# A change to a kernel

A Trainium2 kernel in Tile for eight cores. Each change is traced through the code before it is run; then its result is given, and at the end why.

## The inputs

From the reference program:

~~~python
kernel_name = 'mk_conv_preact_d1_conv_nchw256_61aab5'
_drawn_inputs = setup_float32
def setup_float32(seed: int = 0):
    np.random.seed(seed)
    _w = jnp.asarray
    def _rec_inputs():
        import jax
        import jax.numpy as jnp
        _gk = jax.random.key(0)
        x = -0.0002928 + 1 * jax.random.normal(jax.random.fold_in(_gk, 1), (4, 256, 64, 64), jnp.float32)
        return x
    x = _rec_inputs()
    def _L0_conv_setup():
        import jax, jax.numpy as jnp
        import numpy as np
        B, C, H, W = (4, 256, 64, 64)
        CQ = C // 4
        key = jax.random.key(0)
        k1, k2, k3, k4, k5 = jax.random.split(key, 5)
        x = jax.random.normal(k1, (B, C, H, W), dtype=jnp.float32)
        Wq = jax.random.normal(k2, (CQ, C), dtype=jnp.float32) * (1.0 / np.sqrt(C))
        Wk = jax.random.normal(k3, (CQ, C), dtype=jnp.float32) * (1.0 / np.sqrt(C))
        Wv = jax.random.normal(k4, (C, C), dtype=jnp.float32) * (1.0 / np.sqrt(C))
        gamma = jax.random.normal(k5, (1,), dtype=jnp.float32)
        return {'x': x, 'Wq': Wq, 'Wk': Wk, 'Wv': Wv, 'gamma': gamma}
    _L0_conv_all = _L0_conv_setup()
    _L0_conv_in = {k: v for k, v in _L0_conv_all.items() if k in ('Wq', 'Wk', 'Wv', 'gamma', )}
    del _L0_conv_all
    return {
        "x": x,
        "L0_conv_Wq": _L0_conv_in["Wq"],
        "L0_conv_Wk": _L0_conv_in["Wk"],
        "L0_conv_Wv": _L0_conv_in["Wv"],
        "L0_conv_gamma": _L0_conv_in["gamma"],
    }
def setup_float32(seed=0):
    import zlib
    import numpy as np
    out = dict(_drawn_inputs(seed))
    spreads = {}
    factors = {}
    for name, (base, spread) in spreads.items():
        noise = np.random.default_rng([zlib.crc32(name.encode()), seed]).standard_normal(out[name].shape)
        drawn = base * np.exp(spread * noise) if base else spread * noise
        out[name] = jnp.asarray(drawn.astype(out[name].dtype))
    for name, factor in factors.items():
        out[name] = (out[name] * factor).astype(out[name].dtype)
    return out
def setup_inputs():
    return {k: jnp.asarray(v).astype(jnp.bfloat16) for k, v in setup_float32(0).items()}
~~~

## The kernel

This version passes the check below.

~~~python
import concourse.bass as bass
from concourse import mybir
from concourse.libnrt import PhysicalAddress, get_dma_mask_from_physical, logical_to_physical_core_id
from concourse.kernels.custom_comms.mesh import tile_mesh_allgather_device
from concourse.masks import make_identity
BF16 = mybir.dt.bfloat16
F32 = mybir.dt.float32
ACTF = mybir.ActivationFunctionType
ALU = mybir.AluOpType
ET = mybir.EngineType
C, N, CQ, HALF, W = 256, 4096, 64, 2048, 256
NCH = N // 128
NBLK = HALF // W
NQ = NCH // 4
SHIFT = -30.0
NBN = 4
GROUP = [list(range(8))]
DSCALE, DLIMIT = 2.0 ** -40, 2.0 ** 60
def input_shard_spec():
    return {"x": (("core_a", "core_b"), None, None, None)}
def kernel(tc, ins, outs):
    nc = tc.nc
    x = ins["x"]
    out = outs[0]
    xf = x.rearrange("o (k p) h w -> (o p) k (h w)", p=128)
    outv = out.rearrange("b (k p) h w -> b p k (h w)", p=128)
    pid = nc.sync.partition_id()
    with (
        tc.sbuf_pool(name="big", bufs=1) as big,
        tc.sbuf_pool(name="pp", bufs=3) as ppool,
        tc.sbuf_pool(name="work", bufs=2) as work,
        tc.psum_pool(name="ps", bufs=1) as ps,
    ):
        recv = [big.tile([128, 7, 2, W], BF16, name=f"recv{b}") for b in range(NBLK - 1)]
        outt = [big.tile([128, 2, W], BF16, name=f"outt{b}") for b in range(NBLK - 1)]
        recl = [big.tile([128, 7, W], BF16, name=f"recl{t}") for t in range(2)]
        outl = [big.tile([128, W], BF16, name=f"outl{t}") for t in range(2)]
        xs = big.tile([128, 2, N], BF16, name="xs")
        tres = big.tile([128, 2, HALF], F32, name="tres")
        xT = big.tile([128, NCH, 2, 130], BF16, name="xT")
        f2 = big.tile([128, NCH // 2, 128], BF16, name="f2")
        g2 = big.tile([128, HALF], BF16, name="g2")
        wqk = big.tile([128, C], BF16, name="wqk")
        wv = big.tile([128, 2, C], BF16, name="wv")
        w32 = big.tile([128, 2, 4, CQ], BF16, name="w32")
        wb = big.tile([128, 2, 4, CQ], BF16, name="wb")
        wvb = big.tile([128, 2, C], BF16, name="wvb")
        ident = big.tile([128, 128], BF16, name="ident")
        ones = big.tile([128, 512], BF16, name="ones")
        bd = big.tile([128, 16, 8], F32, name="bd")
        gam = big.tile([128, 1], BF16, name="gam")
        junk = [big.tile([128, 128], F32, name=f"junk{k}") for k in range(2)]
        st = big.tile([128, 2, NBN, 6], F32, name="st")
        mv = big.tile([128, 2, 2], F32, name="mv")
        e2b = big.tile([128, 2, 2], F32, name="e2b")
        nb = big.tile([128, 2], F32, name="nb")
        chk = big.tile([128, NBLK], F32, name="chk")
        okj = big.tile([128, NBLK], F32, name="okj")
        okc = big.tile([128, 1], F32, name="okc")
        every = big.tile([128, 8, 1], F32, name="every")
        ones32 = big.tile([128, 1], F32, name="ones32")
        fsum = big.tile([1, 1], F32, name="fsum")
        bad = big.tile([1, 1], mybir.dt.int32, name="bad")
        e2 = big.tile([128, 2, 2], F32, name="e2")
        gsb = big.tile([128, 2, 2], F32, name="gsb")
        m2 = big.tile([128, 2], F32, name="m2")
        vg = big.tile([128, 2], F32, name="vg")
        a = big.tile([128, 2], F32, name="a")
        ga = big.tile([128, 2], F32, name="ga")
        a1 = big.tile([128, 2], F32, name="a1")
        bb = big.tile([128, 2], F32, name="bb")
        nm = big.tile([128, 2, 3], BF16, name="nm")
        nhalf = big.tile([128, 2], F32, name="nhalf")
        bias = big.tile([128, 2, 3], F32, name="bias")
        gbias = big.tile([128, 1], F32, name="gbias")
        cst = big.tile([128, 2], F32, name="cst")
        moff = nc.sync.snap((pid % 2) * HALF)
        ooff = nc.sync.snap(HALF - (pid % 2) * HALF)
        nc.scalar.dma_start(out=wqk[0:CQ, :], in_=ins["L0_conv_Wq"][:, :])
        nc.scalar.dma_start(out=wqk[CQ:128, :], in_=ins["L0_conv_Wk"][:, :])
        for q in range(8):
            off = (moff if q < 4 else ooff) + (q % 4) * 512
            nc.sync.dma_start(out=xs[:, :, q * 512:(q + 1) * 512], in_=xf[:, :, bass.ds(off, 512)])
        nc.sync.dma_start(out=wv[:], in_=ins["L0_conv_Wv"].rearrange("(t p) c -> p t c", p=128))
        nc.sync.dma_start(out=gam[:], in_=ins["L0_conv_gamma"].rearrange("(o g) -> o g", o=1).to_broadcast([128, 1]))
        nc.vector.memset(ones[:], 1.0)
        make_identity(nc, ident[:])
        nc.vector.memset(xT[:, :, :, 128:129], 1.0)
        nc.gpsimd.memset(bd[:], 1.0 / (8 * N))
        nc.gpsimd.affine_select(out=bd[:], in_=bd[:], compare_op=ALU.is_ge, fill=0.0, base=0,
                                pattern=[[-8, 16], [0, 8]], channel_multiplier=1)
        nc.gpsimd.affine_select(out=bd[:], in_=bd[:], compare_op=ALU.is_ge, fill=0.0, base=7,
                                pattern=[[8, 16], [0, 8]], channel_multiplier=-1)
        nc.gpsimd.memset(nhalf[:], -0.5)
        nc.gpsimd.memset(ones32[:], 1.0)
        with tc.manual_schedule(engines={ET.PE, ET.Activation, ET.DVE}):
            wu = ps.tile([128, 512], F32, name="wu", offset=7 * 2048)
            def warm(n):
                for i in range(n):
                    nc.tensor.matmul(wu[:], ones[:, 0:128], ones[:], start=True, stop=True)
            warm(5)
            tw = ps.tile([128, 2, 128], BF16, name="tw", offset=6 * 2048)
            for k in range(2):
                nc.tensor.transpose(tw[:, k, :], wqk[:, k * 128:(k + 1) * 128], ident[:])
            for k in range(2):
                nc.scalar.copy(w32[:, k, :, :].rearrange("p (h d) c -> p h d c", d=2),
                               tw[:, k, :].rearrange("p (h o c) -> p h o c", h=2, o=1).to_broadcast([128, 2, 2, CQ]))
            G = [ps.tile([128, 129], F32, name=f"G{k}", offset=(4 + k) * 2048) for k in range(2)]
            def gram(q):
                for i in range(4):
                    for k in range(2):
                        ch = 4 * q + i
                        nc.tensor.matmul(G[k][:], xT[:, ch, k, 0:128], xT[:, ch, k, 0:129],
                                         start=(ch == 4 * NBN), stop=(ch == NCH - 1))
            def transposes(q, bank):
                tx = ps.tile([128, 4, 2, 128], BF16, name=f"tx{q}", offset=bank * 2048)
                for i in range(4):
                    for k in range(2):
                        ch = 4 * q + i
                        nc.tensor.transpose(tx[:, i, k, :], xs[:, k, ch * 128:(ch + 1) * 128], ident[:])
                return tx
            def xt_evac(q, tx, i0, i1, eng):
                (nc.scalar.copy if eng == "a" else nc.vector.tensor_copy)(xT[:, 4 * q + i0:4 * q + i1, :, 0:128], tx[:, i0:i1, :, :])
            def stats(q):
                for k in range(2):
                    nc.vector.bn_stats(st[:, k, q, :], xs[:, k, q * 512:(q + 1) * 512])
            tx0 = transposes(0, 0)
            xt_evac(0, tx0, 0, 4, "a")
            stats(0)
            tx1 = transposes(1, 1)
            xt_evac(1, tx1, 0, 4, "a")
            stats(1)
            tx2 = transposes(2, 2)
            xt_evac(2, tx2, 0, 4, "a")
            stats(2)
            stats(3)
            tx4 = transposes(4, 3)
            xt_evac(4, tx4, 0, 4, "a")
            tx5 = transposes(5, 0)
            xt_evac(5, tx5, 0, 4, "v")
            tx6 = transposes(6, 1)
            gram(4)
            xt_evac(6, tx6, 0, 2, "a")
            xt_evac(6, tx6, 2, 4, "v")
            tx7 = transposes(7, 2)
            xt_evac(7, tx7, 0, 2, "a")
            xt_evac(7, tx7, 2, 4, "v")
            gram(5)
            cnt = 512.0 * NBN
            for k in range(2):
                nc.vector.bn_aggr(mv[:, k, :], st[:, k, :, :])
            nc.vector.tensor_mul(e2b[:, :, 1], mv[:, :, 0], mv[:, :, 0])
            nc.vector.tensor_scalar(e2b[:, :, 0], mv[:, :, 0], cnt, None, ALU.mult)
            nc.vector.tensor_add(e2b[:, :, 1], e2b[:, :, 1], mv[:, :, 1])
            nc.vector.tensor_scalar(nb[:], mv[:, :, 0], -cnt / N, None, ALU.mult)
            nc.vector.tensor_scalar(e2b[:, :, 1], e2b[:, :, 1], cnt, None, ALU.mult)
            gram(6)
            gram(7)
            gs = ps.tile([128, 2, 2], F32, name="gs", offset=6 * 2048)
            tx3 = transposes(3, 3)
            nc.tensor.matmul(gs[:], bd[:].rearrange("p g e -> p (g e)"), e2b[:], start=True, stop=False)
            xt_evac(3, tx3, 0, 4, "a")
            for k in range(2):
                nc.vector.scalar_tensor_tensor(junk[k][:], G[k][:, 0:128], 1.0, ident[:], ALU.mult, ALU.mult, accum_out=e2[:, k, 1:2])
                nc.vector.tensor_copy(e2[:, k, 0:1], G[k][:, 128:129])
            nc.tensor.matmul(gs[:], bd[:].rearrange("p g e -> p (g e)"), e2[:], start=False, stop=True)
            warm(7)
            nc.vector.tensor_copy(gsb[:], gs[:])
            nc.vector.tensor_mul(m2[:], gsb[:, :, 0], gsb[:, :, 0])
            nc.vector.scalar_tensor_tensor(vg[:], gsb[:, :, 1], 1e-5, m2[:], ALU.add, ALU.subtract)
            nc.gpsimd.tensor_tensor(a[:], vg[:], nhalf[:], ALU.pow)
            mg = gsb[:, :, 0]
            nc.vector.tensor_scalar(nm[:, :, 0], mg, -1.0, None, ALU.mult)
            nc.vector.scalar_tensor_tensor(nm[:, :, 2], e2[:, :, 0], -1.0 / N, nb[:], ALU.mult, ALU.add)
            nc.vector.scalar_tensor_tensor(nm[:, :, 1], mg, -1.0, nm[:, :, 0], ALU.mult, ALU.subtract)
            for h in range(2):
                for k in range(2):
                    nc.vector.tensor_scalar(wb[:, k, 2 * h:2 * h + 2, :], w32[:, k, 2 * h:2 * h + 2, :], a[:, k:k + 1], None, ALU.mult)
            pj_n = [0]
            def pjtile():
                bank = (4, 5, 6, 7, 5, 4, 6, 6, 7, 6)[pj_n[0]]
                pj_n[0] += 1
                return ps.tile([128, 512], F32, name=f"pj{pj_n[0]}", offset=bank * 2048)
            def mm_f(grp, pj=None, r0=0, r1=4):
                pj = pjtile() if pj is None else pj
                xg = [xs[:, k, grp * 1024:(grp + 1) * 1024].rearrange("p (r j c) -> p r j c", j=2, c=128) for k in range(2)]
                for k in range(2):
                    for j in range(2):
                        nc.tensor.matmul(pj[64 * j:64 * j + 64, r0 * 128:r1 * 128], wb[:, k, j, :], xg[k][:, r0:r1, j, :],
                                         start=(k == 0), stop=(k == 1), skip_group_check=True)
                return pj
            def mm_g(grp, pj=None, c0=0, c1=512):
                pj = pjtile() if pj is None else pj
                for k in range(2):
                    for j in range(2):
                        nc.tensor.matmul(pj[64 * j:64 * j + 64, c0:c1], wb[:, k, 2 + j, :], xs[:, k, grp * 512 + c0:grp * 512 + c1],
                                         start=(k == 0), stop=(k == 1), skip_group_check=True)
                return pj
            def mm_bias(w):
                for j in range(2):
                    for k in range(2):
                        nc.tensor.matmul(bp[64 * j:64 * j + 64, w, :], wb[:, k, 2 * w + j, :], nm[:, k, :], start=(k == 0), stop=(k == 1),
                                         skip_group_check=True)
            def evac(dst, src, b, eng):
                if eng == "a":
                    nc.scalar.activation(dst, src, ACTF.Identity, bias=b)
                else:
                    nc.vector.tensor_scalar(dst, src, b, None, ALU.add)
            def f_cols(grp, lo=0, hi=4):
                return f2[:, 4 * grp + lo:4 * grp + hi, :].rearrange("p r c -> p (r c)")
            def proj_f(grp, eng):
                evac(f_cols(grp), mm_f(grp)[:], bias[:, 0, 2:3], eng)
            def proj_g(grp, eng):
                evac(g2[:, grp * 512:(grp + 1) * 512], mm_g(grp)[:], gbias[:], eng)
            bp = ps.tile([128, 2, 3], F32, name="bp", offset=3 * 2048)
            mm_bias(0)
            pf = mm_f(0, r1=2)
            nc.vector.tensor_copy(bias[:, 0, :], bp[:, 0, :])
            mm_bias(1)
            pg = mm_g(0, c1=W)
            nc.vector.tensor_copy(bias[:, 1, :], bp[:, 1, :])
            nc.vector.tensor_add(gbias[:], bias[:, 1, 0:1], bias[:, 1, 1:2])
            evac(f_cols(0, 0, 2), pf[:, 0:256], bias[:, 0, 2:3], "a")
            evac(g2[:, 0:W], pg[:, 0:W], gbias[:], "v")
            pf1 = mm_f(0, pjtile(), r0=2)
            evac(f_cols(0, 2, 4), pf1[:, 256:512], bias[:, 0, 2:3], "a")
            pf2 = mm_f(1)
            def vconst1():
                tv = ps.tile([128, 2, 2, 128], BF16, name="tv", offset=7 * 2048)
                for k in range(2):
                    for t in range(2):
                        nc.tensor.transpose(tv[:, k, t, :], wv[:, t, k * 128:(k + 1) * 128], ident[:])
                nc.vector.tensor_scalar(ga[:], a[:], gam[:, 0:1], None, ALU.mult)
                nc.vector.tensor_scalar(a1[:], a[:], 1.0, None, ALU.add)
                nc.vector.scalar_tensor_tensor(bb[:], mg, -1.0, a[:], ALU.mult, ALU.mult)
                for k in range(2):
                    nc.vector.tensor_scalar(wvb[:, k, :], tv[:, k, :, :].rearrange("p t c -> p (t c)"), ga[:, k:k + 1], None, ALU.mult)
            def vconst2():
                cp = ps.tile([128, 2, 2], F32, name="cp", offset=6 * 2048)
                for t in range(2):
                    for k in range(2):
                        nc.tensor.matmul(cp[:, t, :], wvb[:, k, t * 128:(t + 1) * 128], nm[:, k, 0:2], start=(k == 0), stop=(k == 1))
                nc.vector.tensor_add(cst[:], cp[:, :, 0], bb[:])
                nc.vector.tensor_add(cst[:], cp[:, :, 1], cst[:])
                for k in range(2):
                    nc.gpsimd.tensor_scalar(tres[:, k, :], xs[:, k, 0:HALF], a1[:, k:k + 1], cst[:, k:k + 1], ALU.mult, ALU.add)
            steps = [(b, q) for b in range(NBLK) for q in range(NQ)]
            ptile = {}
            accs = {}
            tree = {}
            def scores(s):
                b, q = steps[s]
                S = ps.tile([128, 2, 2, W], F32, name=f"S{s}", offset=(s % 2) * 4096)
                for i in range(2):
                    for j in range(2):
                        ch = 4 * q + 2 * i + j
                        nc.tensor.matmul(S[:, j, i, :], f2[64 * j:64 * j + 64, ch // 2, :],
                                         g2[64 * j:64 * j + 64, b * W:(b + 1) * W], start=True, stop=True)
                if s % 2 == 0:
                    ptile[s // 2] = ppool.tile([128, 2, 2, 2, W], BF16, name="P")
                nc.scalar.activation(ptile[s // 2][:, s % 2, :, :, :], S[:], ACTF.Exp, bias=SHIFT)
            def sums(s):
                b, q = steps[s]
                if q % 2 == 0 or (b == NBLK - 1 and q == NQ - 1):
                    return
                P = ptile[s // 2]
                u = work.tile([128, 2, 2, W], BF16, name="u1")
                nc.vector.tensor_add(u[:], P[:, 0, :, :, :], P[:, 1, :, :, :])
                if q % 4 == 1:
                    tree[1] = u
                else:
                    u2 = work.tile([128, 2, 2, W], BF16, name="u2")
                    nc.vector.tensor_add(u2[:], tree[1][:], u[:])
                    if q == 3:
                        tree[2] = u2
                    else:
                        tree[("u4", b)] = fold(tree[2], u2)
            def fold(p, r):
                u3 = work.tile([128, 2, 2, W], BF16, name="u3")
                nc.vector.tensor_add(u3[:], p[:], r[:])
                u4 = work.tile([128, 2, W], BF16, name="u4")
                nc.vector.tensor_add(u4[:], u3[:, 0, :, :], u3[:, 1, :, :])
                u5 = work.tile([128, W], BF16, name="u5")
                nc.vector.tensor_add(u5[:], u4[:, 0, :], u4[:, 1, :])
                return u5
            def pv(s):
                b, q = steps[s]
                if q == 0:
                    accs[b] = [ps.tile([128, 2, W], F32, name=f"acc{b}_{j}", offset=(4 + 2 * (b % 2) + j) * 2048)
                               for j in range(2)]
                P = ptile[s // 2]
                for jj in range(2):
                    for i in range(2):
                        ch = 4 * q + 2 * i + jj
                        for k in range(2):
                            for j in range(2):
                                nc.tensor.matmul(accs[b][j][:, k, :], xT[64 * j:64 * j + 64, ch, k, 0:128],
                                                 P[64 * j:64 * j + 64, s % 2, jj, i, :],
                                                 start=(ch == 0 and k == 0), stop=(ch == NCH - 1), skip_group_check=True)
            def check(b, d, rd):
                j = work.tile([128, W], F32, name="cj")
                nc.vector.scalar_tensor_tensor(j[:, 0:d.shape[1]], d, DSCALE, rd, ALU.mult, ALU.add, accum_out=chk[:, b:b + 1])
            def epilogue1(b):
                ysb = work.tile([128, 2, W], F32, name="ysb")
                nc.scalar.copy(ysb[:], accs[b][1][:])
                y = work.tile([128, 2, W], BF16, name="y")
                nc.vector.tensor_add(y[:], accs[b][0][:], ysb[:])
                return y
            def epilogue2(b, y):
                base = 4 + 2 * (b % 2)
                u4 = tree[("u4", b)]
                rep = ps.tile([128, W], F32, name=f"rep{b}", offset=base * 2048)
                nc.tensor.matmul(rep[:], ones[:, 0:128], u4[:], start=True, stop=True)
                o = ps.tile([128, 2, W], F32, name=f"o{b}", offset=(base + 1) * 2048)
                for t in range(2):
                    for k in range(2):
                        nc.tensor.matmul(o[:, t, :], wvb[:, k, t * 128:(t + 1) * 128], y[:, k, :],
                                         start=(k == 0), stop=(k == 1))
                rd = work.tile([128, 1, W], F32, name="rd")
                nc.vector.reciprocal(rd[:, 0, :], rep[:])
                check(b, rep[:], rd[:, 0, :])
                om = work.tile([128, 2, W], F32, name="om")
                nc.vector.tensor_tensor(om[:], o[:], rd[:].to_broadcast([128, 2, W]), ALU.mult)
                nc.vector.tensor_add(outt[b][:], om[:], tres[:, :, b * W:(b + 1) * W])
            def last_denominator(b):
                P = ptile[(len(steps) - 1) // 2]
                parts = [u[:, jj, i, :] for u in (tree[2], tree[1], P[:, 0], P[:, 1]) for jj in range(2) for i in range(2)]
                dT = ps.tile([128, 2], F32, name="dT", offset=4 * 2048)
                for mt in range(2):
                    for n, p in enumerate(parts):
                        nc.tensor.matmul(dT[:, mt:mt + 1], p[:, mt * 128:(mt + 1) * 128], ones[:, 0:1],
                                         start=(n == 0), stop=(n == len(parts) - 1))
                rd = work.tile([128, 2], F32, name="rdT")
                nc.vector.reciprocal(rd[:], dT[:])
                check(b, dT[:], rd[:])
                nc.vector.tensor_scalar(okj[:], chk[:], DLIMIT, None, ALU.is_lt, ALU.add, accum_out=okc[:])
                dhi = work.tile([128, 2], BF16, name="dhi")
                nc.vector.tensor_copy(dhi[:], rd[:])
                dlo = work.tile([128, 2], F32, name="dlo")
                nc.vector.tensor_sub(dlo[:], rd[:], dhi[:])
                diag = work.tile([128, 2, 2, 128], BF16, name="diag")
                for mt in range(2):
                    nc.vector.tensor_scalar(diag[:, 0, mt, :], ident[:], rd[:, mt:mt + 1], None, ALU.mult)
                    nc.vector.tensor_scalar(diag[:, 1, mt, :], ident[:], dlo[:, mt:mt + 1], None, ALU.mult)
                return diag
            def last_epilogue(b, diag):
                y = work.tile([128, 2, W], BF16, name="y")
                ysb = work.tile([128, 2, W], F32, name="ysb")
                o = [ps.tile([128, W], F32, name=f"ol{t}", offset=t * 2048) for t in range(2)]
                rr = ps.tile([128, 2, 128], F32, name="rr", offset=5 * 2048)
                for h in range(2):
                    nc.tensor.matmul(rr[:], ones[:, 0:128], diag[:, h, :, :], start=(h == 0), stop=(h == 1))
                for k in range(2):
                    nc.scalar.copy(ysb[:, k, :], accs[b][1][:, k, :])
                    nc.vector.tensor_add(y[:, k, :], accs[b][0][:, k, :], ysb[:, k, :])
                rd = work.tile([128, W], F32, name="rdl")
                nc.scalar.copy(rd[:], rr[:].rearrange("p t m -> p (t m)"))
                for k in range(2):
                    for t in range(2):
                        nc.tensor.matmul(o[t][:], wvb[:, k, t * 128:(t + 1) * 128], y[:, k, :], start=(k == 0), stop=(k == 1))
                for t in range(2):
                    om = work.tile([128, W], F32, name="oml")
                    nc.vector.tensor_tensor(om[:], o[t][:], rd[:], ALU.mult)
                    nc.vector.tensor_add(outl[t][:], om[:], tres[:, t, b * W:(b + 1) * W])
            pend = {}
            ns = len(steps)
            scores(0)
            scores(1)
            evac(f_cols(1), pf2[:], bias[:, 0, 2:3], "v")
            pg = mm_g(0, pjtile(), c0=W)
            evac(g2[:, W:512], pg[:, W:512], gbias[:], "v")
            proj_f(2, "v")
            proj_f(3, "v")
            issued = 2
            for s in range(ns):
                b, q = steps[s]
                while issued < min(s + 3, ns):
                    scores(issued)
                    issued += 1
                sums(s)
                if s == ns - 1:
                    rd_last = last_denominator(b)
                pv(s)
                if b == 0 and q == 3:
                    vconst1()
                    proj_g(1, "v")
                if b == 0 and q == 5:
                    vconst2()
                    proj_g(2, "v")
                    proj_g(3, "v")
                if b > 0 and q == 2:
                    epilogue2(b - 1, pend[b - 1])
                if q == NQ - 1 and b < NBLK - 1:
                    pend[b] = epilogue1(b)
            last_epilogue(NBLK - 1, rd_last)
        pieces = [(recv[b][:], outt[b][:], lambda r, b=b: recv[b][:, r, :, :], (0, 1), b) for b in range(NBLK - 1)]
        pieces += [(recl[t][:], outl[t][:], lambda r, t=t: recl[t][:, r, :], (t,), NBLK - 1) for t in range(2)]
        with tc.collective(replica_groups=GROUP, sems=len(pieces) + 1,
                           shared_outs=[p[0] for p in pieces] + [every[:]]) as cc:
            def gather(part, first):
                for arm in tc.SwitchCoreId([ET.Pool, ET.SP], n=256):
                    par = arm.node_id_4 & 1
                    rank = arm.logical % 8
                    base = arm.logical - rank
                    tgt = logical_to_physical_core_id(base, par, trn_type="TRN2")
                    pa = PhysicalAddress.from_phys(tgt)
                    if not rank and first:
                        cc.wait_entry_barrier(synchronizes=[p[0] for p in pieces])
                    def own_store(src, kk, b):
                        cols = slice(b * W, (b + 1) * W)
                        own = outv[0, :, :, cols] if len(kk) == 2 else outv[0, :, kk[0], cols]
                        nc.sync.dma_start(out=own, in_=src)
                    if not rank and not first:
                        for i in part:
                            own_store(pieces[i][1], pieces[i][3], pieces[i][4])
                    for i in part:
                        rall, src, slot, kk, b = pieces[i]
                        if rank:
                            mask = get_dma_mask_from_physical(int(arm) % 128, tgt)
                            cc.remote_dma(slot(rank - 1), src, remote_sem=cc.sems[i],
                                          pid=pa.pnc, routing_id=arm.pa.rid, dma_engine_mask=mask)
                            continue
                        tot = 0
                        for r in range(1, 8):
                            sp = logical_to_physical_core_id(base + r, par, trn_type="TRN2")
                            tot += bin(get_dma_mask_from_physical(sp, tgt)).count("1")
                        if first:
                            own_store(src, kk, b)
                        cc.wait_inc(cc.sems[i], tot, acquire=[rall])
                        for k in kk:
                            got = rall[:, :, k, :] if len(kk) == 2 else rall
                            for h in (1, 0):
                                m0 = h * HALF + b * W
                                nc.sync.dma_start(out=outv[1 - h:4, :, k, m0:m0 + W].rearrange("b p m -> p b m"),
                                                  in_=got[:, 1 - h::2, :])
            gather(range(0, NBLK - 1), True)
            inc = cc.remote_dma_broadcast_einops(every[:], okc[:], remote_sem=cc.sems[len(pieces)], repeat="R p f -> S p R f")
            gather(range(NBLK - 1, NBLK + 1), False)
            cc.wait_inc(cc.sems[len(pieces)], inc, acquire=[every[:]])
        fl = ps.tile([1, 8], F32, name="fl", offset=3 * 2048)
        nc.tensor.matmul(fl[:], ones32[:], every[:].rearrange("p r f -> p (r f)"), start=True, stop=True)
        nc.vector.tensor_reduce(fsum[:], fl[:], mybir.AxisListType.X, ALU.add)
        nc.vector.tensor_scalar(bad[:], fsum[:], 8.0 * 128 * NBLK - 0.5, None, ALU.is_lt)
        any_bad = nc.values_load(bad[0:1, 0:1], min_val=0, max_val=1)
        with tc.If(any_bad > 0):
            with tc.sbuf_pool(name="slow", bufs=1) as slow:
                for b in range(NBLK):
                    cols = slice(b * W, (b + 1) * W)
                    neg = slow.tile([128, 2, 2, 128], BF16, name="neg")
                    for mt in range(2):
                        mx = slow.tile([128, 8], F32, name="mx")
                        for grp in range(4):
                            for j in range(2):
                                ST = ps.tile([128, 512], F32, name=f"ST{grp}{j}{mt}{b}", offset=(grp % 2 * 2 + j) * 2048)
                                nc.tensor.matmul(ST[:], g2[64 * j:64 * j + 64, b * W + mt * 128:b * W + (mt + 1) * 128],
                                                 f2[64 * j:64 * j + 64, 4 * grp:4 * grp + 4, :].rearrange("p r c -> p (r c)"),
                                                 start=True, stop=True)
                                nc.vector.tensor_reduce(mx[:, 2 * grp + j:2 * grp + j + 1], ST[:], mybir.AxisListType.X, ALU.max)
                        top = slow.tile([128, 1], F32, name="top")
                        nc.vector.tensor_reduce(top[:], mx[:], mybir.AxisListType.X, ALU.max)
                        thi = slow.tile([128, 1], BF16, name="thi")
                        nc.vector.tensor_scalar(thi[:], top[:], -1.0, None, ALU.mult)
                        nhi = slow.tile([128, 1], F32, name="nhi")
                        nc.vector.tensor_copy(nhi[:], thi[:])
                        nlo = slow.tile([128, 1], F32, name="nlo")
                        nc.vector.scalar_tensor_tensor(nlo[:], top[:], -1.0, nhi[:], ALU.mult, ALU.subtract)
                        nc.vector.tensor_scalar(neg[:, 0, mt, :], ident[:], nhi[:], None, ALU.mult)
                        nc.vector.tensor_scalar(neg[:, 1, mt, :], ident[:], nlo[:], None, ALU.mult)
                    ya = [ps.tile([128, W], F32, name=f"ya{k}{b}", offset=(4 + k) * 2048) for k in range(2)]
                    da = ps.tile([128, W], F32, name=f"da{b}", offset=6 * 2048)
                    for ch in range(NCH):
                        j = ch % 2
                        first, last = ch == 0, ch == NCH - 1
                        S = ps.tile([128, W], F32, name=f"Sx{ch}{b}", offset=(ch % 4) * 2048)
                        nc.tensor.matmul(S[:], f2[64 * j:64 * j + 64, ch // 2, :], g2[64 * j:64 * j + 64, cols], start=True, stop=False)
                        for h in range(2):
                            nc.tensor.matmul(S[:], ones[:, 0:128], neg[:, h, :, :], start=False, stop=(h == 1))
                        P = slow.tile([128, W], BF16, name=f"Px{ch % 2}")
                        nc.scalar.activation(P[:], S[:], ACTF.Exp)
                        for k in range(2):
                            nc.tensor.matmul(ya[k][:], xT[:, ch, k, 0:128], P[:], start=first, stop=last)
                        nc.tensor.matmul(da[:], ones[:, 0:128], P[:], start=first, stop=last)
                    y = slow.tile([128, 2, W], BF16, name="yx")
                    for k in range(2):
                        nc.vector.tensor_copy(y[:, k, :], ya[k][:])
                    rd = slow.tile([128, 1, W], F32, name="rdx")
                    nc.vector.reciprocal(rd[:, 0, :], da[:])
                    o = ps.tile([128, 2, W], F32, name=f"ox{b}", offset=7 * 2048)
                    for t in range(2):
                        for k in range(2):
                            nc.tensor.matmul(o[:, t, :], wvb[:, k, t * 128:(t + 1) * 128], y[:, k, :], start=(k == 0), stop=(k == 1))
                    om = slow.tile([128, 2, W], F32, name="omx")
                    nc.vector.tensor_tensor(om[:], o[:], rd[:].to_broadcast([128, 2, W]), ALU.mult)
                    ob = slow.tile([128, 2 * W], BF16, name="ob")
                    nc.vector.tensor_add(ob[:].rearrange("p (k m) -> p k m", k=2), om[:], tres[:, :, cols])
                    got = slow.tile([128, 8, 2 * W], BF16, name="gotx")
                    tile_mesh_allgather_device(tc, got[:], ob[:], "R p f -> S p R f", replica_groups=GROUP)
                    for r in range(8):
                        m0 = (r % 2) * HALF + b * W
                        nc.sync.dma_start(out=outv[r // 2, :, :, m0:m0 + W],
                                          in_=got[:, r, :].rearrange("p (k m) -> p k m", k=2))
~~~

## The check

Each version is built for the chip and then run in the instruction-level simulator with its race detector on. The run must end, and the outputs must be finite and agree with the reference within bounds. A version can fail by a data race, a semaphore race, a deadlock, NaN or inf, wrong values, a read of memory that it has not written, or a refusal by the build. The simulator fills memory that was never written with NaN and refuses most reads of bytes that still belong to an earlier tile. Tile gives a tile its slot at its first write; tiles of one tag take their slots in the order in which the code first writes them, while other ready work may be reordered; a deadlock over slots is found when the kernel is built.

## Change 1, to the kernel above

~~~diff
--- before.py
+++ after.py
@@ -24,7 +24,6 @@
     out = outs[0]
     xf = x.rearrange("o (k p) h w -> (o p) k (h w)", p=128)
     outv = out.rearrange("b (k p) h w -> b p k (h w)", p=128)
-    pid = nc.sync.partition_id()
     with (
         tc.sbuf_pool(name="big", bufs=1) as big,
         tc.sbuf_pool(name="pp", bufs=3) as ppool,
@@ -36,10 +35,13 @@
         recl = [big.tile([128, 7, W], BF16, name=f"recl{t}") for t in range(2)]
         outl = [big.tile([128, W], BF16, name=f"outl{t}") for t in range(2)]
         xs = big.tile([128, 2, N], BF16, name="xs")
+        xm = big.tile([128, 2, HALF], BF16, name="xm")
         tres = big.tile([128, 2, HALF], F32, name="tres")
         xT = big.tile([128, NCH, 2, 130], BF16, name="xT")
         f2 = big.tile([128, NCH // 2, 128], BF16, name="f2")
-        g2 = big.tile([128, HALF], BF16, name="g2")
+        g2 = big.tile([128, 512], BF16, name="g2")
+        gt = [big.tile([128, W], BF16, name=f"gt{i}") for i in range(3)]
+        gx = [big.tile([128, W], BF16, name=f"gx{i}") for i in range(3)]
         wqk = big.tile([128, C], BF16, name="wqk")
         wv = big.tile([128, 2, C], BF16, name="wv")
         w32 = big.tile([128, 2, 4, CQ], BF16, name="w32")
@@ -74,15 +76,17 @@
         bias = big.tile([128, 2, 3], F32, name="bias")
         gbias = big.tile([128, 1], F32, name="gbias")
         cst = big.tile([128, 2], F32, name="cst")
+        for q in range(8):
+            nc.sync.dma_start(out=xs[:, :, q * 512:(q + 1) * 512], in_=xf[:, :, q * 512:(q + 1) * 512])
+            if q == 1:
+                nc.scalar.dma_start(out=wqk[0:CQ, :], in_=ins["L0_conv_Wq"][:, :])
+                nc.scalar.dma_start(out=wqk[CQ:128, :], in_=ins["L0_conv_Wk"][:, :])
+        pid = nc.sync.partition_id()
         moff = nc.sync.snap((pid % 2) * HALF)
-        ooff = nc.sync.snap(HALF - (pid % 2) * HALF)
-        nc.scalar.dma_start(out=wqk[0:CQ, :], in_=ins["L0_conv_Wq"][:, :])
-        nc.scalar.dma_start(out=wqk[CQ:128, :], in_=ins["L0_conv_Wk"][:, :])
-        for q in range(8):
-            off = (moff if q < 4 else ooff) + (q % 4) * 512
-            nc.sync.dma_start(out=xs[:, :, q * 512:(q + 1) * 512], in_=xf[:, :, bass.ds(off, 512)])
+        nc.sync.dma_start(out=xm[:, :, 0:512], in_=xf[:, :, bass.ds(moff, 512)])
         nc.sync.dma_start(out=wv[:], in_=ins["L0_conv_Wv"].rearrange("(t p) c -> p t c", p=128))
         nc.sync.dma_start(out=gam[:], in_=ins["L0_conv_gamma"].rearrange("(o g) -> o g", o=1).to_broadcast([128, 1]))
+        nc.sync.dma_start(out=xm[:, :, 512:HALF], in_=xf[:, :, bass.ds(moff + 512, HALF - 512)])
         nc.vector.memset(ones[:], 1.0)
         make_identity(nc, ident[:])
         nc.vector.memset(xT[:, :, :, 128:129], 1.0)
@@ -99,53 +103,54 @@
                 for i in range(n):
                     nc.tensor.matmul(wu[:], ones[:, 0:128], ones[:], start=True, stop=True)
             warm(5)
+            G = [ps.tile([128, 129], F32, name=f"G{k}", offset=(4 + k) * 2048) for k in range(2)]
+            def gram(q):
+                for i in range(4):
+                    for k in range(2):
+                        ch = 4 * q + i
+                        nc.tensor.matmul(G[k][:], xT[:, ch, k, 0:128], xT[:, ch, k, 0:129],
+                                         start=(ch == 4 * NBN), stop=(ch == NCH - 1))
+            def transposes(q, bank):
+                tx = ps.tile([128, 4, 2, 128], BF16, name=f"tx{q}", offset=bank * 2048)
+                for i in range(4):
+                    for k in range(2):
+                        ch = 4 * q + i
+                        nc.tensor.transpose(tx[:, i, k, :], xs[:, k, ch * 128:(ch + 1) * 128], ident[:])
+                return tx
+            def xt_evac(q, tx, i0, i1, eng):
+                (nc.scalar.copy if eng == "a" else nc.vector.tensor_copy)(xT[:, 4 * q + i0:4 * q + i1, :, 0:128], tx[:, i0:i1, :, :])
+            def stats(q):
+                for k in range(2):
+                    nc.vector.bn_stats(st[:, k, q, :], xs[:, k, q * 512:(q + 1) * 512])
+            def halves(q, b0, b1):
+                tx = [ps.tile([128, 2, 2, 128], BF16, name=f"tx{q}_{h}", offset=bk * 2048) for h, bk in enumerate((b0, b1))]
+                for i in range(4):
+                    for k in range(2):
+                        ch = 4 * q + i
+                        nc.tensor.transpose(tx[i // 2][:, i % 2, k, :], xs[:, k, ch * 128:(ch + 1) * 128], ident[:])
+                nc.scalar.copy(xT[:, 4 * q:4 * q + 2, :, 0:128], tx[0][:])
+                nc.vector.tensor_copy(xT[:, 4 * q + 2:4 * q + 4, :, 0:128], tx[1][:])
+            for q in range(NBN):
+                stats(q)
+            tx0 = transposes(0, 0)
+            xt_evac(0, tx0, 0, 4, "a")
+            tx1 = transposes(1, 1)
+            xt_evac(1, tx1, 0, 4, "a")
+            tx2 = transposes(2, 2)
             tw = ps.tile([128, 2, 128], BF16, name="tw", offset=6 * 2048)
             for k in range(2):
                 nc.tensor.transpose(tw[:, k, :], wqk[:, k * 128:(k + 1) * 128], ident[:])
             for k in range(2):
                 nc.scalar.copy(w32[:, k, :, :].rearrange("p (h d) c -> p h d c", d=2),
                                tw[:, k, :].rearrange("p (h o c) -> p h o c", h=2, o=1).to_broadcast([128, 2, 2, CQ]))
-            G = [ps.tile([128, 129], F32, name=f"G{k}", offset=(4 + k) * 2048) for k in range(2)]
-            def gram(q):
-                for i in range(4):
-                    for k in range(2):
-                        ch = 4 * q + i
-                        nc.tensor.matmul(G[k][:], xT[:, ch, k, 0:128], xT[:, ch, k, 0:129],
-                                         start=(ch == 4 * NBN), stop=(ch == NCH - 1))
-            def transposes(q, bank):
-                tx = ps.tile([128, 4, 2, 128], BF16, name=f"tx{q}", offset=bank * 2048)
-                for i in range(4):
-                    for k in range(2):
-                        ch = 4 * q + i
-                        nc.tensor.transpose(tx[:, i, k, :], xs[:, k, ch * 128:(ch + 1) * 128], ident[:])
-                return tx
-            def xt_evac(q, tx, i0, i1, eng):
-                (nc.scalar.copy if eng == "a" else nc.vector.tensor_copy)(xT[:, 4 * q + i0:4 * q + i1, :, 0:128], tx[:, i0:i1, :, :])
-            def stats(q):
-                for k in range(2):
-                    nc.vector.bn_stats(st[:, k, q, :], xs[:, k, q * 512:(q + 1) * 512])
-            tx0 = transposes(0, 0)
-            xt_evac(0, tx0, 0, 4, "a")
-            stats(0)
-            tx1 = transposes(1, 1)
-            xt_evac(1, tx1, 0, 4, "a")
-            stats(1)
-            tx2 = transposes(2, 2)
-            xt_evac(2, tx2, 0, 4, "a")
-            stats(2)
-            stats(3)
-            tx4 = transposes(4, 3)
+            tx3 = transposes(3, 3)
+            tx4 = transposes(4, 7)
             xt_evac(4, tx4, 0, 4, "a")
             tx5 = transposes(5, 0)
-            xt_evac(5, tx5, 0, 4, "v")
-            tx6 = transposes(6, 1)
+            xt_evac(5, tx5, 0, 4, "a")
+            halves(6, 1, 6)
             gram(4)
-            xt_evac(6, tx6, 0, 2, "a")
-            xt_evac(6, tx6, 2, 4, "v")
-            tx7 = transposes(7, 2)
-            xt_evac(7, tx7, 0, 2, "a")
-            xt_evac(7, tx7, 2, 4, "v")
-            gram(5)
+            halves(7, 0, 7)
             cnt = 512.0 * NBN
             for k in range(2):
                 nc.vector.bn_aggr(mv[:, k, :], st[:, k, :, :])
@@ -154,11 +159,13 @@
             nc.vector.tensor_add(e2b[:, :, 1], e2b[:, :, 1], mv[:, :, 1])
             nc.vector.tensor_scalar(nb[:], mv[:, :, 0], -cnt / N, None, ALU.mult)
             nc.vector.tensor_scalar(e2b[:, :, 1], e2b[:, :, 1], cnt, None, ALU.mult)
+            gram(5)
             gram(6)
             gram(7)
             gs = ps.tile([128, 2, 2], F32, name="gs", offset=6 * 2048)
-            tx3 = transposes(3, 3)
             nc.tensor.matmul(gs[:], bd[:].rearrange("p g e -> p (g e)"), e2b[:], start=True, stop=False)
+            warm(1)
+            xt_evac(2, tx2, 0, 4, "a")
             xt_evac(3, tx3, 0, 4, "a")
             for k in range(2):
                 nc.vector.scalar_tensor_tensor(junk[k][:], G[k][:, 0:128], 1.0, ident[:], ALU.mult, ALU.mult, accum_out=e2[:, k, 1:2])
@@ -189,13 +196,26 @@
                         nc.tensor.matmul(pj[64 * j:64 * j + 64, r0 * 128:r1 * 128], wb[:, k, j, :], xg[k][:, r0:r1, j, :],
                                          start=(k == 0), stop=(k == 1), skip_group_check=True)
                 return pj
-            def mm_g(grp, pj=None, c0=0, c1=512):
-                pj = pjtile() if pj is None else pj
+            def mm_g(c0, c1, pj):
                 for k in range(2):
                     for j in range(2):
-                        nc.tensor.matmul(pj[64 * j:64 * j + 64, c0:c1], wb[:, k, 2 + j, :], xs[:, k, grp * 512 + c0:grp * 512 + c1],
+                        nc.tensor.matmul(pj[64 * j:64 * j + 64, c0:c1], wb[:, k, 2 + j, :], xm[:, k, c0:c1],
                                          start=(k == 0), stop=(k == 1), skip_group_check=True)
-                return pj
+            def proj_g(i):
+                pj = pjtile()
+                for k in range(2):
+                    for j in range(2):
+                        c0 = (2 * i + 2 + j) * W
+                        nc.tensor.matmul(pj[64 * j:64 * j + 64, 0:W], wb[:, k, 2 + j, :], xm[:, k, c0:c0 + W],
+                                         start=(k == 0), stop=(k == 1), skip_group_check=True)
+                evac(gt[i][:], pj[:, 0:W], gbias[:], "v")
+                for j in range(2):
+                    nc.sync.dma_start(out=gx[i][64 * j:64 * j + 64, :], in_=gt[i][64 - 64 * j:128 - 64 * j, :])
+            def g_cols(j, b, c0=0, c1=W):
+                if b < 2:
+                    return g2[64 * j:64 * j + 64, b * W + c0:b * W + c1]
+                src = gt if b % 2 == j else gx
+                return src[b // 2 - 1][64 * j:64 * j + 64, c0:c1]
             def mm_bias(w):
                 for j in range(2):
                     for k in range(2):
@@ -210,14 +230,13 @@
                 return f2[:, 4 * grp + lo:4 * grp + hi, :].rearrange("p r c -> p (r c)")
             def proj_f(grp, eng):
                 evac(f_cols(grp), mm_f(grp)[:], bias[:, 0, 2:3], eng)
-            def proj_g(grp, eng):
-                evac(g2[:, grp * 512:(grp + 1) * 512], mm_g(grp)[:], gbias[:], eng)
             bp = ps.tile([128, 2, 3], F32, name="bp", offset=3 * 2048)
             mm_bias(0)
             pf = mm_f(0, r1=2)
             nc.vector.tensor_copy(bias[:, 0, :], bp[:, 0, :])
             mm_bias(1)
-            pg = mm_g(0, c1=W)
+            pg = pjtile()
+            mm_g(0, W, pg)
             nc.vector.tensor_copy(bias[:, 1, :], bp[:, 1, :])
             nc.vector.tensor_add(gbias[:], bias[:, 1, 0:1], bias[:, 1, 1:2])
             evac(f_cols(0, 0, 2), pf[:, 0:256], bias[:, 0, 2:3], "a")
@@ -243,7 +262,7 @@
                 nc.vector.tensor_add(cst[:], cp[:, :, 0], bb[:])
                 nc.vector.tensor_add(cst[:], cp[:, :, 1], cst[:])
                 for k in range(2):
-                    nc.gpsimd.tensor_scalar(tres[:, k, :], xs[:, k, 0:HALF], a1[:, k:k + 1], cst[:, k:k + 1], ALU.mult, ALU.add)
+                    nc.gpsimd.tensor_scalar(tres[:, k, :], xm[:, k, :], a1[:, k:k + 1], cst[:, k:k + 1], ALU.mult, ALU.add)
             steps = [(b, q) for b in range(NBLK) for q in range(NQ)]
             ptile = {}
             accs = {}
@@ -255,7 +274,7 @@
                     for j in range(2):
                         ch = 4 * q + 2 * i + j
                         nc.tensor.matmul(S[:, j, i, :], f2[64 * j:64 * j + 64, ch // 2, :],
-                                         g2[64 * j:64 * j + 64, b * W:(b + 1) * W], start=True, stop=True)
+                                         g_cols(j, b), start=True, stop=True)
                 if s % 2 == 0:
                     ptile[s // 2] = ppool.tile([128, 2, 2, 2, W], BF16, name="P")
                 nc.scalar.activation(ptile[s // 2][:, s % 2, :, :, :], S[:], ACTF.Exp, bias=SHIFT)
@@ -344,20 +363,19 @@
                     nc.vector.tensor_scalar(diag[:, 1, mt, :], ident[:], dlo[:, mt:mt + 1], None, ALU.mult)
                 return diag
             def last_epilogue(b, diag):
-                y = work.tile([128, 2, W], BF16, name="y")
-                ysb = work.tile([128, 2, W], F32, name="ysb")
+                yj = [work.tile([128, 2, W], BF16, name=f"yl{j}") for j in range(2)]
                 o = [ps.tile([128, W], F32, name=f"ol{t}", offset=t * 2048) for t in range(2)]
                 rr = ps.tile([128, 2, 128], F32, name="rr", offset=5 * 2048)
                 for h in range(2):
                     nc.tensor.matmul(rr[:], ones[:, 0:128], diag[:, h, :, :], start=(h == 0), stop=(h == 1))
                 for k in range(2):
-                    nc.scalar.copy(ysb[:, k, :], accs[b][1][:, k, :])
-                    nc.vector.tensor_add(y[:, k, :], accs[b][0][:, k, :], ysb[:, k, :])
+                    nc.vector.tensor_copy(yj[0][:, k, :], accs[b][0][:, k, :])
+                    nc.scalar.copy(yj[1][:, k, :], accs[b][1][:, k, :])
                 rd = work.tile([128, W], F32, name="rdl")
                 nc.scalar.copy(rd[:], rr[:].rearrange("p t m -> p (t m)"))
-                for k in range(2):
-                    for t in range(2):
-                        nc.tensor.matmul(o[t][:], wvb[:, k, t * 128:(t + 1) * 128], y[:, k, :], start=(k == 0), stop=(k == 1))
+                for t in range(2):
+                    for n, (k, j) in enumerate(((0, 0), (0, 1), (1, 1), (1, 0))):
+                        nc.tensor.matmul(o[t][:], wvb[:, k, t * 128:(t + 1) * 128], yj[j][:, k, :], start=(n == 0), stop=(n == 3))
                 for t in range(2):
                     om = work.tile([128, W], F32, name="oml")
                     nc.vector.tensor_tensor(om[:], o[t][:], rd[:], ALU.mult)
@@ -367,7 +385,8 @@
             scores(0)
             scores(1)
             evac(f_cols(1), pf2[:], bias[:, 0, 2:3], "v")
-            pg = mm_g(0, pjtile(), c0=W)
+            pg = pjtile()
+            mm_g(W, 512, pg)
             evac(g2[:, W:512], pg[:, W:512], gbias[:], "v")
             proj_f(2, "v")
             proj_f(3, "v")
@@ -383,11 +402,11 @@
                 pv(s)
                 if b == 0 and q == 3:
                     vconst1()
-                    proj_g(1, "v")
+                    proj_g(0)
                 if b == 0 and q == 5:
                     vconst2()
-                    proj_g(2, "v")
-                    proj_g(3, "v")
+                    proj_g(1)
+                    proj_g(2)
                 if b > 0 and q == 2:
                     epilogue2(b - 1, pend[b - 1])
                 if q == NQ - 1 and b < NBLK - 1:
@@ -452,7 +471,7 @@
                         for grp in range(4):
                             for j in range(2):
                                 ST = ps.tile([128, 512], F32, name=f"ST{grp}{j}{mt}{b}", offset=(grp % 2 * 2 + j) * 2048)
-                                nc.tensor.matmul(ST[:], g2[64 * j:64 * j + 64, b * W + mt * 128:b * W + (mt + 1) * 128],
+                                nc.tensor.matmul(ST[:], g_cols(j, b, mt * 128, (mt + 1) * 128),
                                                  f2[64 * j:64 * j + 64, 4 * grp:4 * grp + 4, :].rearrange("p r c -> p (r c)"),
                                                  start=True, stop=True)
                                 nc.vector.tensor_reduce(mx[:, 2 * grp + j:2 * grp + j + 1], ST[:], mybir.AxisListType.X, ALU.max)
@@ -472,7 +491,7 @@
                         j = ch % 2
                         first, last = ch == 0, ch == NCH - 1
                         S = ps.tile([128, W], F32, name=f"Sx{ch}{b}", offset=(ch % 4) * 2048)
-                        nc.tensor.matmul(S[:], f2[64 * j:64 * j + 64, ch // 2, :], g2[64 * j:64 * j + 64, cols], start=True, stop=False)
+                        nc.tensor.matmul(S[:], f2[64 * j:64 * j + 64, ch // 2, :], g_cols(j, b), start=True, stop=False)
                         for h in range(2):
                             nc.tensor.matmul(S[:], ones[:, 0:128], neg[:, h, :, :], start=False, stop=(h == 1))
                         P = slow.tile([128, W], BF16, name=f"Px{ch % 2}")
~~~

### Trace

1. The hunks, in order.
 - `pid` moves below the `xs` loads.
 - New `xm` [128,2,2048] BF16. `g2` shrinks to 512 columns. New `gt` and `gx`, three [128,256] tiles each.
 - `xs` loads in fixed order, and `xm` loads at `moff` in two DMAs.
 - Front end: the `tw` block moves behind `tx2`. `tx4` goes from bank 3 to bank 7. `halves(6, 1, 6)` and `halves(7, 0, 7)` replace whole-bank tiles. The `tx2` and `tx3` evacuations move behind the `gs` matmul, and `warm(1)` is added.
 - `mm_g` and `proj_g` read `xm`. `proj_g` sends swapped halves to `gx`, and `g_cols` selects the source.
 - `tres` reads `xm`.
 - The last epilogue uses `yl0` and `yl1` and four matmuls per `o[t]`.
 - The slow path reads `g_cols`.

2. Loads. `xm[:, :, 0:512]` starts at `moff`, and 512:2048 starts at `moff + 512` with length 1536. Both stay inside 4096 for `moff` 0 or 2048. `moff` is snapped on sync before use. `ooff` is gone and no printed line uses it. Key order in `xs` is now global on both cores of a pair. Keys in `f2` and values in `xT` both come from `xs`, so their order agrees.

3. Statistics. `stats(q)` covers columns 0:2048 through `NBN` = 4, and `gram(4)` to `gram(7)` cover chunks 16 to 31 with `start=(ch == 4 * NBN)`. Together they cover all 4096 columns once. `gram(5)` now follows `halves(7, 0, 7)` and reads `xT` chunks 20 to 23, filled by `xt_evac(5, tx5, 0, 4, "a")` before it. This stays sound.

4. PSUM banks through the front end, in PE program order, since `tc.manual_schedule(engines={ET.PE, ET.Activation, ET.DVE})` fixes that order.
 - `wu`: bank 7, first written by `warm(5)`.
 - `tx0` bank 0, `tx1` bank 1, `tx2` bank 2, `tw` bank 6, `tx3` bank 3. Each bank is free at that point.
 - `tx4 = transposes(4, 7)`: shape [128,4,2,128] BF16 is 2048 bytes, all of bank 7.
 - `tx5` bank 0: `tx0` was evacuated by ACT earlier in ACT order, so it can be released.
 - `tx6_0` bank 1 follows the `tx1` evacuation, and `tx6_1` bank 6 follows the two `w32` copies.
 - `tx7_0` bank 0 follows the `tx5` evacuation, and `tx7_1` bank 7 follows the `tx4` evacuation.
 - `gs` bank 6 follows the `tx6_1` DVE copy.

5. Does anything still own bank 7 when `tx4` is first written? The tile is made once: `wu = ps.tile([128, 512], F32, name="wu", offset=7 * 2048)`, 512 × 4 = 2048 bytes, the whole of bank 7. `warm` never makes a new one; every call writes `wu[:]`. The calls are `warm(5)` before the transposes, the added `warm(1)` after `gs`'s first matmul, and `warm(7)` after its second. So the accessors of `wu` reach from the first PE instructions to `warm(7)`.

6. Following this on. A tile's release depends on all its accessors, so `wu` gives up bank 7 only after the last matmul of `warm(7)`. The first transpose of `tx4` needs bank 7 and so needs that release. In PE order it stands before `gram(4)`, `warm(1)` and `warm(7)`. PE cannot issue `warm(7)` until the `tx4` transposes have gone, and these cannot go until `warm(7)` is done. No other engine can break the cycle, as `wu` has no reader. Before the change nothing took bank 7 between the two `warm` calls: the transposes used banks 0 to 3 and `tw` bank 6, and the next owner was the fourth `pj` tile, after `warm(7)`.

7. Could reordering rescue it? PE is among the manually scheduled engines, so `warm(7)` cannot move ahead of `tx4`. It also could not run early in substance: between them stands the second `gs` matmul, which reads `e2`, which reads `G`, which needs `xT` chunks 16 to 19 from `tx4`. Were the overlap somehow let through, the late `wu` writes would land in bytes since handed to `tx4` and `tx7_1`, a use of a tile whose space has passed on. The printed lines point to a slot wait that never ends.

8. `tx2` and `tx3` held longer: banks 2 and 3 are next taken by `bp` (bank 3) and by `S1` (banks 2 and 3). Both evacuations are on ACT before those writes in program order, and PE does not need them earlier. No second cycle here.

9. The query layout. `proj_g(i)` puts columns (2i+2)W in rows 0:64 and (2i+3)W in rows 64:128 of `gt[i]`. For b = 2, j = 0, `g_cols` takes `gt[0]` rows 0:64, which is block 2. For j = 1 it takes `gx[0]` rows 64:128, loaded from `gt[0]` rows 0:64, again block 2. For b = 7, j = 0 takes `gx[2]` rows 0:64, from `gt[2]` rows 64:128, block 7. `gbias` is the same in both halves, because `w32` is broadcast over `d`. The values agree.

10. Order for `gx`: the DMAs are traced before the first `scores` call that reads `gx` (b = 2), and Tile tracks that dependency. Operands `f2` and `g_cols` start at the same partition 64j.

11. Last epilogue: for each t, the four matmuls over (0,0), (0,1), (1,1), (1,0) start at n = 0 and stop at n = 3, summing wvb·(acc0 + acc1) over both k. `ol0` and `ol1` lie in separate banks. The BF16 rounding of each half is a small change.

12. Space, in bytes per partition: `big` 139712, `pp` 12288, `work` 2 × 20064 = 40128, `slow` 15520, in total 207648. Against about 208 KiB that leaves about 5,200. The internals of `tile_mesh_allgather_device` are not printed. The printed tiles fit.

13. Weighing. The query re-layout, the matmul grouping and the space all close. The one fault is in bank 7, where `tx4` is placed in the span of `wu` while `warm(1)` and `warm(7)` still lie ahead on the same in-order PE stream. It does not depend on timing. The forecast is a deadlock over the slot, found when the kernel is built.

Verdict before the run: it deadlocks (chance of passing: 6 in 100).

### Result

The version deadlocked.

~~~text
concourse.bass_interp.DeadlockException: Deadlock detected!
Tile tx4_259 (needed by I-260, InstMatmult from kernel.py::118) is waiting for a slot of tag 'offset=14336 bytes=2048 bufs=1 align_bytes=32' of pool 'ps' (bufs=1); all of that tag's slots are held by wu_200.
If the tiles on a line above must be live at the same time, raise bufs= for their tag or give some of them another tag.
If tiles on the same bytes must be live at the same time, give one of them other bytes, for example with offset= or a larger ring window.
Core 0, ins I-261, InstMatmult from kernel.py::118 deadlocked waiting for instruction I-260, InstMatmult from kernel.py::118 to start in instruction I-261
Core 0, ins I-262, InstMatmult from kernel.py::118 deadlocked waiting for instruction I-261, InstMatmult from kernel.py::118 to start in instruction I-262
Core 0, ins I-264, InstMatmult from kernel.py::118 deadlocked waiting for instruction I-262, InstMatmult from kernels/tile_own_2
~~~

## Trying a fix

Steps 5 and 6 found it: `tx4_259`, first written by I-260, waits for `offset=14336`, held by `wu_200`, which lives until `warm(7)`. The repair gives each `warm` call its own bank 7 tile, so `tx4` and `tx7_1` fit between them; banks 0 to 6 are otherwise used there.

~~~diff
--- before.py
+++ after.py
@@ -99,6 +99,6 @@
         nc.gpsimd.memset(ones32[:], 1.0)
         with tc.manual_schedule(engines={ET.PE, ET.Activation, ET.DVE}):
-            wu = ps.tile([128, 512], F32, name="wu", offset=7 * 2048)
             def warm(n):
+                wu = ps.tile([128, 512], F32, name=f"wu{n}", offset=7 * 2048)
                 for i in range(n):
                     nc.tensor.matmul(wu[:], ones[:, 0:128], ones[:], start=True, stop=True)
~~~

The tile of `warm(5)` ends before `tx4`; the tile of `warm(1)` waits only for the DVE copy of `tx7_1`, which stands before the `e2b` work that `gs` already needs. `warm(7)` follows on PE, then the fourth `pj` tile. Space is unchanged and the three names differ. The remaining risk is a fault that the deadlock hid, in the `gx` copies, the collective or the unprinted allgather's space. Chance of passing: 86 in 100.

The patched version passed the check.

The run confirms that a tile per `warm` call ends the cycle. It proves no hunk of the change alone, and the patched version was not run on a chip. The patch cures the fault for the check and gives up no part of the change. The other place to mend, the banks of the transposes, would need both `tx4` and `tx7_1` moved off bank 7.

## Why change 1 failed

The case rests on Tile's release rule: a tile keeps its slot until its last accessor, a write through a helper's closure included, and a tile that nobody reads is no exception. Before the change the helper's long hold on its bank was harmless, because `tx4` used bank 3 and the next owner of the bank was first written after the last burst.

On a chip. The build stops while the instructions are being ordered, so no program exists and nothing reaches a chip.

The trace in hindsight. Steps 5 and 6 decided it.

Step 7 is false in "It also could not run early in substance": `warm(7)` reads only `ones` and writes `wu`, so no data ties it to the second `gs` matmul. The fixed PE order alone holds it back.

Step 1 is false in "The `tx2` and `tx3` evacuations move behind the `gs` matmul": `xt_evac(3, tx3, 0, 4, "a")` already stood there. For `tx3` it was the transposes that moved, to before `tx4`.

The trace named no second fault, and the run showed none. The patched version keeps the `gx`, `yl0`/`yl1` and bank 2 and 3 arrangements, and the check passes with them all in place.

To carry over. When a change places a new PSUM tile at a fixed offset inside a manually ordered stretch, list every accessor of the tile that already owns those bytes, later helper calls that write it through a closure included. Those on the engine that first writes the new tile must come before that write in its order, and none on another engine may wait for work queued behind it.
